# Start-up of the residual block: first image loaded and prepared in two row groups, first products gated per half, warm-up matmul dropped

A Trainium2 kernel in raw Bass, reviewed for correctness before it was run.

## The reference

~~~python
import numpy as np
import jax
import jax.numpy as jnp
def _softmax(x, axis=-1):
    return jax.nn.softmax(x, axis=axis)
def _gelu(x):
    return jax.nn.gelu(x, approximate=True)
def _silu(x):
    return jax.nn.silu(x)
def _sigmoid(x):
    return jax.nn.sigmoid(x)
def _layernorm(x, axis=-1, eps=1e-05):
    m = jnp.mean(x, axis=axis, keepdims=True)
    v = jnp.var(x, axis=axis, keepdims=True)
    return (x - m) / jnp.sqrt(v + eps)
def _scatter_add(tgt, idx, src, axis=0):
    return tgt.at[idx].add(src)
def _segment_sum(src, seg, n):
    return jax.ops.segment_sum(src, seg, n)
kernel_name = 'mk_conv_seq_d1_conv_nchw256_r4_f70084'
def setup_inputs(seed: int=0):
    np.random.seed(seed)
    _w = jnp.asarray
    def _rec_inputs():
        import jax
        import jax.numpy as jnp
        _gk = jax.random.key(seed)
        x = -0.0002091 + 1 * jax.random.normal(jax.random.fold_in(_gk, 1), (32, 64, 56, 56), jnp.float32)
        return x
    x = _rec_inputs()
    def _L0_conv_setup():
        import jax, jax.numpy as jnp
        import numpy as np
        EPS = 1e-05
        def _conv3x3(x, w, stride=1):
            return jax.lax.conv_general_dilated(x, w, window_strides=(stride, stride), padding=((1, 1), (1, 1)), dimension_numbers=('NCHW', 'OIHW', 'NCHW'))
        def _bn(x, gamma, beta, mean, var):
            inv = gamma * jax.lax.rsqrt(var + EPS)
            return x * inv[None, :, None, None] + (beta - mean * inv)[None, :, None, None]
        key = jax.random.key(seed)
        ks = jax.random.split(key, 11)
        N, C, H, W = (32, 64, 56, 56)
        x = jax.random.normal(ks[0], (N, C, H, W), dtype=jnp.float32)
        fan = C * 9
        w1 = jax.random.normal(ks[1], (C, C, 3, 3), dtype=jnp.float32) / np.sqrt(fan)
        w2 = jax.random.normal(ks[2], (C, C, 3, 3), dtype=jnp.float32) / np.sqrt(fan)
        g1 = jax.random.uniform(ks[3], (C,), dtype=jnp.float32, minval=0.5, maxval=1.5)
        b1 = jax.random.normal(ks[4], (C,), dtype=jnp.float32) * 0.1
        m1 = jax.random.normal(ks[5], (C,), dtype=jnp.float32) * 0.1
        v1 = jax.random.uniform(ks[6], (C,), dtype=jnp.float32, minval=0.5, maxval=1.5)
        g2 = jax.random.uniform(ks[7], (C,), dtype=jnp.float32, minval=0.5, maxval=1.5)
        b2 = jax.random.normal(ks[8], (C,), dtype=jnp.float32) * 0.1
        m2 = jax.random.normal(ks[9], (C,), dtype=jnp.float32) * 0.1
        v2 = jax.random.uniform(ks[10], (C,), dtype=jnp.float32, minval=0.5, maxval=1.5)
        return {'x': x, 'w1': w1, 'g1': g1, 'b1': b1, 'm1': m1, 'v1': v1, 'w2': w2, 'g2': g2, 'b2': b2, 'm2': m2, 'v2': v2}
    _L0_conv_all = _L0_conv_setup()
    _L0_conv_in = {k: v for k, v in _L0_conv_all.items() if k in ('w1', 'g1', 'b1', 'm1', 'v1', 'w2', 'g2', 'b2', 'm2', 'v2')}
    del _L0_conv_all
    return {'x': x, 'L0_conv_w1': _L0_conv_in['w1'], 'L0_conv_g1': _L0_conv_in['g1'], 'L0_conv_b1': _L0_conv_in['b1'], 'L0_conv_m1': _L0_conv_in['m1'], 'L0_conv_v1': _L0_conv_in['v1'], 'L0_conv_w2': _L0_conv_in['w2'], 'L0_conv_g2': _L0_conv_in['g2'], 'L0_conv_b2': _L0_conv_in['b2'], 'L0_conv_m2': _L0_conv_in['m2'], 'L0_conv_v2': _L0_conv_in['v2']}
def reference(x, L0_conv_w1, L0_conv_g1, L0_conv_b1, L0_conv_m1, L0_conv_v1, L0_conv_w2, L0_conv_g2, L0_conv_b2, L0_conv_m2, L0_conv_v2):
    import jax
    import jax.numpy as jnp
    def _L0_conv_ref(x, w1, g1, b1, m1, v1, w2, g2, b2, m2, v2):
        import jax, jax.numpy as jnp
        import numpy as np
        EPS = 1e-05
        def _conv3x3(x, w, stride=1):
            return jax.lax.conv_general_dilated(x, w, window_strides=(stride, stride), padding=((1, 1), (1, 1)), dimension_numbers=('NCHW', 'OIHW', 'NCHW'))
        def _bn(x, gamma, beta, mean, var):
            inv = gamma * jax.lax.rsqrt(var + EPS)
            return x * inv[None, :, None, None] + (beta - mean * inv)[None, :, None, None]
        identity = x
        out = jax.nn.relu(_bn(_conv3x3(x, w1, stride=1), g1, b1, m1, v1))
        out = _bn(_conv3x3(out, w2, stride=1), g2, b2, m2, v2)
        return jax.nn.relu(out + identity)
    def _gn(v, G=32, eps=1e-05):
        B_, C_, H_, W_ = v.shape
        g = v.reshape(B_, G, C_ // G, H_, W_)
        m = jnp.mean(g, axis=(2, 3, 4), keepdims=True)
        s = jnp.var(g, axis=(2, 3, 4), keepdims=True)
        return ((g - m) / jnp.sqrt(s + eps)).reshape(v.shape)
    def _ln_c(v, eps=1e-06):
        m = jnp.mean(v, axis=1, keepdims=True)
        s = jnp.var(v, axis=1, keepdims=True)
        return (v - m) / jnp.sqrt(s + eps)
    def _ln_t(v, eps=1e-05):
        m = jnp.mean(v, axis=-1, keepdims=True)
        s = jnp.var(v, axis=-1, keepdims=True)
        return (v - m) / jnp.sqrt(s + eps)
    def _to_tokens(v):
        B_, C_, H_, W_ = v.shape
        return v.reshape(B_, C_, H_ * W_).transpose(0, 2, 1)
    def _from_tokens(t, like):
        B_, C_, H_, W_ = like.shape
        return t.transpose(0, 2, 1).reshape(B_, C_, H_, W_)
    x = _L0_conv_ref(x, L0_conv_w1, L0_conv_g1, L0_conv_b1, L0_conv_m1, L0_conv_v1, L0_conv_w2, L0_conv_g2, L0_conv_b2, L0_conv_m2, L0_conv_v2)
    return x
_drawn_inputs = setup_inputs
def setup_inputs(seed=0):
    import zlib
    import numpy as np
    out = dict(_drawn_inputs(seed))
    spreads = {}
    factors = {}
    for name, (base, spread) in spreads.items():
        noise = np.random.default_rng([zlib.crc32(name.encode()), seed]).standard_normal(out[name].shape)
        drawn = base * np.exp(spread * noise) if base else spread * noise
        out[name] = jnp.asarray(drawn.astype(out[name].dtype))
    for name, factor in factors.items():
        out[name] = (out[name] * factor).astype(out[name].dtype)
    return out
~~~

## The kernel before

This version passed the check below.

~~~python
from contextlib import ExitStack
import concourse.bass as bass
from concourse import mybir
F32 = mybir.dt.float32
F32R = mybir.dt.float32r
ALU = mybir.AluOpType
ACT = mybir.ActivationFunctionType
EPS = 1e-5
XBUFS = 2
ROWS, COLUMNS = 56, 56
TBUFS = 4
X_BLOCKS = ((0, 0, 1, 0), (0, 1, 0, 0), (0, 1, 1, 1), (1, 0, 0, 1), (1, 0, 1, 2), (1, 1, 0, 2))
HID_BLOCKS = ((0, 0, 0, 1), (0, 0, 1, 0), (0, 1, 0, 0), (1, 0, 1, 2), (1, 1, 0, 2), (1, 1, 1, 1))
OUTER = {1: {3: 0, 0: 1}, 2: {3: 0, 0: 1}}
WARM_UP = 1
EVEN, ODD, SUM_T1, SUM_T2 = range(4)
def residual_block(nc, x, w1, w2, params, out):
    N, _, C, _ = x.shape
    H, W = ROWS, COLUMNS
    P = 2 * C
    NQ = H // 2
    NP = NQ + 1
    WQ = W // 2
    assert P == 128 and N % 4 == 0 and N > 8
    HALF1 = ((0, (NP + 1) // 2), ((NP + 1) // 2, NP))
    HALF2 = ((0, NQ // 2), (NQ // 2, NQ))
    MAXN = HALF1[0][1] * WQ
    HPLANE = NP * (WQ + 1) + 1
    XPLANE = NQ * (WQ + 1) + 1
    RUN = NQ * (WQ + 1)
    with ExitStack() as ctx:
        def sb(name, shape, dt=F32):
            return ctx.enter_context(nc.sbuf_tensor(name, shape, dt))
        def sem(name):
            return ctx.enter_context(nc.semaphore(name))
        x_sb = sb("x_sb", [P, XBUFS, 2 * (XPLANE + 1)])
        x_outer = sb("x_outer", [P, 2, RUN])
        x_inner = sb("x_inner", [P, TBUFS, 2, RUN])
        x_hi = sb("x_hi", [P, 2, 4, NQ, WQ], F32R)
        x_lo = sb("x_lo", [P, 2, 4, NQ, WQ], F32R)
        hidden = sb("hidden", [P, 2 * (HPLANE + 1)])
        t_inner = sb("t_inner", [P, 2, NP, WQ])
        t_outer = sb("t_outer", [P, 2, NP, WQ])
        ti_hi = sb("ti_hi", [P, 2, NP, WQ], F32R)
        ti_lo = sb("ti_lo", [P, 2, NP, WQ], F32R)
        h_hi = sb("h_hi", [P, 2, 2, NP, WQ], F32R)
        h_lo = sb("h_lo", [P, 2, 2, NP, WQ], F32R)
        z = sb("z", [P, 2, 2, MAXN])
        out_sb = sb("out_sb", [P, 2, 2, (NQ // 2) * WQ])
        spare = {1: z[:].rearrange("p h s r -> p (h s r)"), 2: out_sb[:].rearrange("p h s r -> p (h s r)")}
        w_raw = {conv: spare[conv][:, 0:6 * P].rearrange("p (k f c) -> p k f c", k=3, f=2) for conv in (1, 2)}
        w_sum = {conv: spare[conv][:, 6 * P:8 * P].rearrange("p (f c) -> p f c", f=2) for conv in (1, 2)}
        COLS = 2 + C
        bn = sb("bn", [P, 2 * COLS + 4])
        gamma = bn[:, COLS:2 * COLS]
        var = sb("var", [P, COLS])
        inv = sb("inv", [P, COLS])
        tmp = sb("tmp", [P, COLS])
        half_inv = sb("half_inv", [P, COLS])
        bias = sb("bias", [P, 2])
        wmat = {1: sb("w1_mat", [P, 4, 2, P]), 2: sb("w2_mat", [P, 4, 2, P])}
        w_hi = {1: sb("w1_hi", [P, 4, 2, P], F32R), 2: sb("w2_hi", [P, 4, 2, P], F32R)}
        w_lo = {1: sb("w1_lo", [P, 4, 2, P], F32R), 2: sb("w2_lo", [P, 4, 2, P], F32R)}
        psum = ctx.enter_context(nc.psum_tensor("psum", [P, 2, 4, 512], F32))
        x_in = [sem(f"x_in{i}") for i in range(XBUFS)]
        w_in = {1: sem("w1_in"), 2: sem("w2_in")}
        bn_in = sem("bn_in")
        zeroed = sem("zeroed")
        bits_set = sem("bits_set")
        bn_step = sem("bn_step")
        var_ready = sem("var_ready")
        std_ready = sem("std_ready")
        recip_ready = sem("recip_ready")
        newton = sem("newton")
        bias_ready = sem("bias_ready")
        w2_scaled = sem("w2_scaled")
        prep = {1: sem("prep1"), 2: sem("prep2")}
        outer_taps = {1: sem("outer_taps1"), 2: sem("outer_taps2")}
        whi_ready = {1: sem("whi1"), 2: sem("whi2")}
        wlo_ready = {1: sem("wlo1"), 2: sem("wlo2")}
        first_sum = sem("first_sum")
        even_in = [sem(f"even_in{i}") for i in range(TBUFS)]
        summed = [sem(f"summed{i}") for i in range(TBUFS)]
        tx_ready = {"inner": sem("tx_inner"), "outer": sem("tx_outer")}
        xhi_ready = {"inner": sem("xhi_inner"), "outer": sem("xhi_outer")}
        xlo_ready = {"inner": sem("xlo_inner"), "outer": sem("xlo_outer")}
        th_ready, hhi_ready, hlo_ready = (
            {which: sem(f"{what}_{which}") for which in ("t1", "t2", "outer")} for what in ("th", "hhi", "hlo"))
        inner = {1: sem("inner1"), 2: sem("inner2")}
        z_ready = {1: sem("z1_ready"), 2: sem("z2_ready")}
        res_ready = sem("res_ready")
        joined = {1: sem("joined1"), 2: sem("joined2")}
        outer = {1: sem("outer1"), 2: sem("outer2")}
        hidden_ready = sem("hidden_ready")
        out_ready = sem("out_ready")
        stored = [sem("stored_a"), sem("stored_b")]
        last_bank, last_copy = sem("last_bank"), sem("last_copy")
        x_rows = x.rearrange("n p c r -> n (p c) r")
        out_rows = out.rearrange("n p c s (h r) -> n (p c) h s r", h=2)
        hid_data = hidden[:, 0:2 * (HPLANE + 1)].rearrange("p (s r) -> p s r", s=2)[:, :, 0:NP * (WQ + 1)] \
            .rearrange("p s (r c) -> p s r c", c=WQ + 1)
        hid_cols = hidden[:, 0:2 * HPLANE].rearrange("p (s r) -> p s r", s=2)[:, :, 0:NP * (WQ + 1)] \
            .rearrange("p s (r c) -> p s r c", c=WQ + 1)
        def wait(eng, semaphore, value):
            if isinstance(value, int) and value <= 0:
                return
            eng.wait_ge(semaphore, value)
        def run(eng, step):
            for s in (0, 1):
                step(s, s % 4)
            with eng.Fori(0, (N - 8) // 4) as turn:
                for k in range(4):
                    step(turn * 4 + (2 + k), (2 + k) % 4)
            for s in range(N - 6, N + 2):
                step(s, s % 4)
        def is_step(s, number):
            return isinstance(s, int) and s == number
        def there_is(s, image):
            return not isinstance(s, int) or 0 <= image < N
        def chain(eng, semaphore):
            done = [0]
            def after(ins):
                done[0] += 1
                ins.then_inc(semaphore, 1)
                eng.wait_ge(semaphore, done[0])
            return after
        def double_inner_filters(eng, conv, after):
            w, mat, total = w_raw[conv], wmat[conv], w_sum[conv]
            after(eng.tensor_tensor(total, w[:, 0], w[:, 2], ALU.add))
            eng.tensor_tensor(mat[:, 2], total, w[:, 1], ALU.subtract).then_inc(prep[conv], 1)
            eng.tensor_tensor(mat[:, 1], total, w[:, 1], ALU.add).then_inc(prep[conv], 1)
        def double_outer_filters(conv):
            nc.scalar.activation(wmat[conv][:, 0], w_raw[conv][:, 0], ACT.Copy, scale=2.0)
            nc.scalar.activation(wmat[conv][:, 3], w_raw[conv][:, 2], ACT.Copy,
                                 scale=-2.0).then_inc(outer_taps[conv], 1)
        def high_weights(conv):
            nc.scalar.wait_ge(prep[conv], 3)
            nc.scalar.wait_ge(outer_taps[conv], 1)
            nc.scalar.activation(w_hi[conv][:], wmat[conv][:], ACT.Copy).then_inc(whi_ready[conv], 1)
        def low_weights(eng, conv):
            eng.wait_ge(whi_ready[conv], 1)
            eng.tensor_tensor(w_lo[conv][:], wmat[conv][:], w_hi[conv][:].bitcast(F32),
                              ALU.subtract).then_inc(wlo_ready[conv], 1)
        def landed(n, k):
            return (n - k) * (16 // TBUFS) + (16 if k else 0)
        def runs(cells, first, step):
            return cells[:, first:first + 2 * step].rearrange("p (s r) -> p s r", s=2)[:, :, 0:RUN]
        def x_full(which, k):
            full, places = (x_outer[:], slice(0, 2)) if which == "outer" else (x_inner[:, k], slice(2, 4))
            return full.rearrange("p s (j c) -> p s j c", c=WQ + 1)[:, :, :, 0:WQ], places
        def x_part(t, k, places):
            return t[:, k % 2, places]
        def until(n, k):
            return (n - k % 2) * 8 + 16
        def hidden_rows(half):
            return slice(0, NP) if half is None else slice(*HALF1[half])
        def hidden_parts(which, b, half=None):
            rows = hidden_rows(half)
            if which != "outer":
                i = ("t1", "t2").index(which)
                return t_inner[:, i, rows], ti_hi[:, i, rows], ti_lo[:, i, rows]
            return t_outer[:, :, rows], h_hi[:, b, :, rows], h_lo[:, b, :, rows]
        def split_of_x(which, n):
            return n - 1 if which == "outer" else n
        def splits(which, n):
            return n + 1 if which == "outer" else n
        def before_conv2(n):
            return (2, n - 1) if isinstance(n, int) and n == N - 1 else (1, n + 1)
        def load(eng, n, k):
            eng.dma_start(x_sb[:, k % XBUFS, :], x_rows[n]).then_inc(x_in[k % XBUFS], 16)
        block = ctx.enter_context(nc.Block())
        @block.sync
        def _(sp):
            def store(n, half):
                if is_step(n, N - 1) and half == 1:
                    for side in range(2):
                        sp.wait_ge(last_copy, side + 1)
                        sp.dma_start(out_rows[n][:, half, side:side + 1],
                                     out_sb[:, half, side:side + 1]).then_inc(stored[half], 16)
                    return
                wait(sp, out_ready, 2 * n + half + 1)
                sp.dma_start(out_rows[n][:, half], out_sb[:, half]).then_inc(stored[half], 16)
            def load_even(n, k):
                sp.dma_start(x_inner[:, k, 0], x_rows[n][:, 0:RUN]).then_inc(even_in[k], 16)
            sp.dma_start(w_raw[1], w1).then_inc(w_in[1], 16)
            load(sp, 0, 0)
            load_even(1, 1)
            sp.dma_start(w_raw[2], w2).then_inc(w_in[2], 16)
            load(sp, 1, 1)
            load_even(2, 2)
            def step(s, k):
                if not isinstance(s, int) or 0 <= s < N - 2:
                    wait(sp, tx_ready["outer"], s + 3 - XBUFS)
                    load(sp, s + 2, k + 2)
                if there_is(s, s - 2):
                    store(s - 2, 0)
                    store(s - 2, 1)
                if not isinstance(s, int) or 0 <= s < N - 3:
                    wait(sp, res_ready, 2 * s)
                    load_even(s + 3, (k + 3) % 4)
            run(sp, step)
            for half in range(2):
                sp.wait_ge(stored[half], 16 * (N + half))
        @block.gpsimd
        def _(pool):
            nc.gpsimd.memset(hidden[:, 0:MAXN], 0.0).then_inc(zeroed, 1)
            nc.gpsimd.memset(hidden[:, MAXN:], 0.0).then_inc(zeroed, 1)
            def add_odd(n, k):
                pool.wait_ge(even_in[k], landed(n, k))
                odd = x_rows[n][:, XPLANE + 1:XPLANE + 1 + RUN]
                pool.dma_start(x_inner[:, k, 0], odd, accum_op=ALU.add).then_inc(summed[k], 16)
            add_odd(1, 1)
            after = chain(pool, bn_step)
            pool.wait_ge(newton, 4)
            after(pool.tensor_tensor(inv[:], inv[:], gamma, ALU.mult))
            pool.tensor_scalar(half_inv[:], inv[:], 0.5, None, ALU.mult)
            after(pool.tensor_tensor(bias[:], bn[:, 2 * COLS + 2:], inv[:, 0:2], ALU.mult))
            pool.tensor_tensor(bias[:], bn[:, 2 * COLS:2 * COLS + 2], bias[:], ALU.subtract).then_inc(bias_ready, 1)
            def step(s, k):
                if there_is(s, s + 2):
                    add_odd(s + 2, (k + 2) % 4)
            run(pool, step)
        @block.vector
        def _(dve):
            def norm():
                after = chain(dve, newton)
                dve.wait_ge(std_ready, 1)
                nc.vector.reciprocal(inv[:], inv[:]).then_inc(recip_ready, 1)
                dve.wait_ge(recip_ready, 1)
                after(nc.vector.tensor_tensor(tmp[:], inv[:], inv[:], ALU.mult))
                after(nc.vector.tensor_tensor(tmp[:], tmp[:], var[:], ALU.mult))
                after(nc.vector.tensor_scalar(tmp[:], tmp[:], -0.5, 1.5, ALU.mult, ALU.add))
                after(nc.vector.tensor_tensor(inv[:], inv[:], tmp[:], ALU.mult))
            def scale_filters_2():
                dve.wait_ge(w_in[2], 16)
                dve.wait_ge(bn_step, 2)
                part = w_raw[2].rearrange("p k f (s c) -> p (k f) s c", c=C)
                scale = half_inv[:, 2:].unsqueeze(1).unsqueeze(1).broadcast_to((P, 6, 2, C))
                nc.vector.tensor_tensor(part, part, scale, ALU.mult).then_inc(w2_scaled, 1)
            def first_x():
                dve.wait_ge(x_in[0], 16)
                cells = runs(x_sb[:, 0], 0, XPLANE + 1).rearrange("p s (j c) -> p s j c", c=WQ + 1)
                planes = x_full("inner", 0)[0]
                nc.vector.tensor_tensor(planes[:, 1], cells[:, 1, :, 0:WQ], cells[:, 0, :, 0:WQ],
                                        ALU.subtract).then_inc(tx_ready["inner"], 1)
                nc.vector.tensor_tensor(planes[:, 0], cells[:, 0, :, 0:WQ], cells[:, 1, :, 0:WQ],
                                        ALU.add).then_inc(first_sum, 1)
                cells = x_sb[:, 0, 0:2 * XPLANE].rearrange("p (s r) -> p s r", s=2)[:, :, 0:RUN] \
                    .rearrange("p s (j c) -> p s j c", c=WQ + 1)
                nc.vector.tensor_tensor(t_outer[:, :, 0:NQ], cells[:, :, :, 0:WQ], cells[:, :, :, 1:WQ + 1],
                                        ALU.subtract).then_inc(tx_ready["outer"], 1)
            dve.wait_ge(w_in[1], 16)
            double_inner_filters(dve, 1, chain(dve, prep[1]))
            dve.wait_ge(bn_in, 16)
            nc.vector.tensor_scalar(var[:], bn[:, 0:COLS], EPS, None, ALU.add).then_inc(var_ready, 1)
            first_x()
            norm()
            def difference_x(n, k):
                dve.wait_ge(x_in[k % XBUFS], until(n, k))
                wait(dve, res_ready, 2 * (n - TBUFS) + 2)
                cells = runs(x_sb[:, k % XBUFS], 0, XPLANE + 1).rearrange("p s (j c) -> p s j c", c=WQ + 1)
                nc.vector.tensor_tensor(x_full("inner", k)[0][:, 1], cells[:, 1, :, 0:WQ], cells[:, 0, :, 0:WQ],
                                        ALU.subtract).then_inc(tx_ready["inner"], 1)
            def outer_x(n, k):
                if is_step(n, 2):
                    dve.wait_ge(outer[1], 4)
                wait(dve, xlo_ready["outer"], n - 2)
                cells = x_sb[:, k % XBUFS]
                nc.vector.tensor_tensor(x_outer[:], runs(cells, 0, XPLANE), runs(cells, 1, XPLANE),
                                        ALU.subtract).then_inc(tx_ready["outer"], 1)
            def split_x(which, n, k):
                full, places = x_full(which, k)
                dve.wait_ge(xhi_ready[which], split_of_x(which, n))
                nc.vector.tensor_tensor(x_part(x_lo, k, places), full,
                                        x_part(x_hi, k, places).bitcast(F32),
                                        ALU.subtract).then_inc(xlo_ready[which], 1)
            def join(conv, n, half, before):
                r0, r1 = (HALF1, HALF2)[conv - 1][half]
                width = (r1 - r0) * WQ
                dve.wait_ge(z_ready[conv], 2 * n + half + 1)
                dve.wait_ge(inner[conv], 2 * (2 * n + half) + 2)
                wait(dve, *((hidden_ready if before[0] == 1 else out_ready), 2 * before[1] + half + 1))
                t1 = psum[:, half, SUM_T1, 0:width].unsqueeze(1).broadcast_to((P, 2, width))
                nc.vector.tensor_tensor(psum[:, half, EVEN:ODD + 1, 0:width], t1, z[:, half, :, 0:width],
                                        ALU.add).then_inc(joined[conv], 1)
            def sum_hidden(n, half=None):
                rows = hidden_rows(half)
                dve.wait_ge(hidden_ready, 2 * n + (2 if half is None else half + 1))
                if not isinstance(n, int) or n < 2:
                    wait(dve, inner[2], 4 * n)
                nc.vector.tensor_tensor(t_inner[:, 0, rows], hid_data[:, 0, rows, 0:WQ], hid_data[:, 1, rows, 0:WQ],
                                        ALU.add).then_inc(th_ready["t1"], 1)
            def difference_hidden(n, half=None):
                rows = hidden_rows(half)
                wait(dve, hlo_ready["t2"], n - 1)
                nc.vector.tensor_tensor(t_inner[:, 1, rows], hid_data[:, 1, rows, 0:WQ], hid_data[:, 0, rows, 0:WQ],
                                        ALU.subtract).then_inc(th_ready["t2"], 1)
            def outer_hidden(n, half=None):
                rows = hidden_rows(half)
                if is_step(n, 0):
                    dve.wait_ge(hidden_ready, 2)
                if is_step(n, N - 1):
                    dve.wait_ge(hidden_ready, 2 * n + half + 1)
                wait(dve, hlo_ready["outer"], n)
                nc.vector.tensor_tensor(t_outer[:, :, rows], hid_cols[:, :, rows, 0:WQ],
                                        hid_cols[:, :, rows, 1:WQ + 1], ALU.subtract).then_inc(th_ready["outer"], 1)
            def split_hidden(which, n, b, half=None):
                full, hi, lo = hidden_parts(which, b, half)
                dve.wait_ge(hhi_ready[which], splits(which, n) + (half or 0))
                nc.vector.tensor_tensor(lo, full, hi.bitcast(F32), ALU.subtract).then_inc(hlo_ready[which], 1)
            def step(s, k):
                ahead, now, last = there_is(s, s + 1), there_is(s, s), there_is(s, s - 1)
                ka, kl = (k + 1) % 4, (k + 3) % 4
                if is_step(s, N):
                    sum_hidden(N - 1, 0)
                    difference_hidden(N - 1, 0)
                    outer_hidden(N - 1, 0)
                    join(2, N - 2, 1, before_conv2(N - 2))
                    outer_hidden(N - 1, 1)
                    sum_hidden(N - 1, 1)
                    difference_hidden(N - 1, 1)
                    split_hidden("t1", N - 1, kl % 2, 0)
                    split_hidden("t2", N - 1, kl % 2, 0)
                    split_hidden("outer", N - 1, kl % 2, 0)
                    split_hidden("t1", N - 1, kl % 2, 1)
                    split_hidden("t2", N - 1, kl % 2, 1)
                    split_hidden("outer", N - 1, kl % 2, 1)
                    join(2, N - 1, 0, before_conv2(N - 1))
                    return
                if is_step(s, 0):
                    join(1, 0, 0, (2, -2))
                    low_weights(dve, 1)
                    difference_x(1, 1)
                    join(1, 0, 1, (2, -2))
                    outer_x(1, 1)
                    split_x("inner", 1, 1)
                    scale_filters_2()
                    dve.wait_ge(w2_scaled, 1)
                    double_inner_filters(dve, 2, chain(dve, prep[2]))
                    return
                if is_step(s, 1):
                    sum_hidden(0)
                    join(1, 1, 0, (2, -1))
                    outer_hidden(0)
                    difference_hidden(0)
                    difference_x(2, 2)
                    low_weights(dve, 2)
                    join(1, 1, 1, (2, -1))
                    split_hidden("outer", 0, 0)
                    split_x("inner", 2, 2)
                    join(2, 0, 0, before_conv2(0))
                    outer_x(2, 2)
                    return
                if ahead:
                    difference_x(s + 1, ka)
                if last:
                    sum_hidden(s - 1)
                    difference_hidden(s - 1)
                if there_is(s, s - 2):
                    join(2, s - 2, 1, before_conv2(s - 2))
                if last:
                    outer_hidden(s - 1)
                if now:
                    split_x("outer", s, k)
                    join(1, s, 0, (2, s - 2))
                if last:
                    split_hidden("t1", s - 1, kl % 2)
                    split_hidden("t2", s - 1, kl % 2)
                    split_hidden("outer", s - 1, kl % 2)
                if now:
                    join(1, s, 1, (2, s - 2))
                if ahead:
                    outer_x(s + 1, ka)
                    split_x("inner", s + 1, ka)
                if last:
                    join(2, s - 1, 0, before_conv2(s - 1))
            run(dve, step)
        @block.scalar
        def _(act):
            act.dma_start(bn[:], params).then_inc(bn_in, 16)
            act.wait_ge(w_in[1], 16)
            double_outer_filters(1)
            act.wait_ge(var_ready, 1)
            nc.scalar.activation(inv[:], var[:], ACT.Sqrt).then_inc(std_ready, 1)
            high_weights(1)
            def high_x(which, n, k):
                full, places = x_full(which, k)
                if which == "inner":
                    act.wait_ge(summed[k], landed(n, k))
                act.wait_ge(tx_ready[which], n + 1)
                wait(act, outer[1], 2 * (n - 1))
                nc.scalar.activation(x_part(x_hi, k, places), full, ACT.Copy).then_inc(xhi_ready[which], 1)
            def residual(n, k, half):
                j0, j1 = HALF2[half]
                width = (j1 - j0) * WQ
                before = before_conv2(n)
                act.wait_ge(joined[before[0]], 2 * before[1] + half + 1)
                for i, bank, share in ((0, SUM_T1, 0.5), (1, SUM_T2, -0.5)):
                    ins = nc.scalar.activation(psum[:, half, bank, 0:width].rearrange("p (j q) -> p j q", q=WQ),
                                               x_full("inner", k)[0][:, i, j0:j1], ACT.Copy, scale=share)
                ins.then_inc(res_ready, 1)
            def high_hidden(which, n, b, half=None):
                full, hi, _ = hidden_parts(which, b, half)
                act.wait_ge(th_ready[which], n + 1 + (half or 0))
                wait(act, *((inner[2], 4 * n) if which != "outer" else (outer[2], 2 * (n - 1))))
                nc.scalar.activation(hi, full, ACT.Copy).then_inc(hhi_ready[which], 1)
            def copy_sum(conv, n, half):
                r0, r1 = (HALF1, HALF2)[conv - 1][half]
                width = (r1 - r0) * WQ
                act.wait_ge(inner[conv], 2 * (2 * n + half) + 1)
                t2 = psum[:, half, SUM_T2, 0:width]
                if conv == 1:
                    nc.scalar.activation(z[:, half, 0, 0:width], t2, ACT.Copy)
                    ins = nc.scalar.activation(z[:, half, 1, 0:width], t2, ACT.Copy, scale=-1.0)
                else:
                    nc.scalar.activation(z[:, half, 0, 0:width], t2, ACT.Identity, bias=bias[:, 1:2])
                    ins = nc.scalar.activation(z[:, half, 1, 0:width], t2, ACT.Identity, bias=bias[:, 1:2],
                                               scale=-1.0)
                ins.then_inc(z_ready[conv], 1)
            def relu(rows, pairs, sums):
                return nc.scalar.activation(hid_data[rows, :, pairs, 0:WQ], sums[rows], ACT.Relu,
                                            bias=bias[rows, 0:1], scale=half_inv[rows, 0:1])
            def relu_hidden(n, half):
                k0, k1 = HALF1[half]
                act.wait_ge(outer[1], 2 * n + half + 1)
                wait(act, th_ready["outer"], n)
                if is_step(n, 1):
                    act.wait_ge(th_ready["t1"], 1)
                    act.wait_ge(th_ready["t2"], 1)
                src = psum[:, half, EVEN:ODD + 1, 0:(k1 - k0) * WQ].rearrange("p s (r q) -> p s r q", q=WQ)
                if half == 0:
                    relu(slice(0, C), 0, src[:, :, 0, :])
                    relu(slice(0, P), slice(1, k1), src[:, :, 1:, :]).then_inc(hidden_ready, 1)
                else:
                    end = k1 - k0 - 1
                    relu(slice(C, P), NP - 1, src[:, :, end, :])
                    relu(slice(0, P), slice(k0, NP - 1), src[:, :, 0:end, :]).then_inc(hidden_ready, 1)
            def relu_out(n, half):
                j0, j1 = HALF2[half]
                if is_step(n, N - 1) and half == 1:
                    act.wait_ge(stored[half], 16 * n)
                    for side in range(2):
                        act.wait_ge(last_bank, side + 1)
                        nc.scalar.activation(out_sb[:, half, side], psum[:, half, EVEN + side, 0:(j1 - j0) * WQ],
                                             ACT.Relu).then_inc(last_copy, 1)
                    return
                act.wait_ge(outer[2], 2 * n + half + 1)
                wait(act, stored[half], 16 * n)
                nc.scalar.activation(out_sb[:, half], psum[:, half, EVEN:ODD + 1, 0:(j1 - j0) * WQ],
                                     ACT.Relu).then_inc(out_ready, 1)
            def step(s, k):
                ahead, now, last = there_is(s, s + 1), there_is(s, s), there_is(s, s - 1)
                ka, kl = (k + 1) % 4, (k + 3) % 4
                if is_step(s, N):
                    residual(N - 1, kl, 0)
                    high_hidden("t1", N - 1, kl % 2, 0)
                    high_hidden("t2", N - 1, kl % 2, 0)
                    high_hidden("outer", N - 1, kl % 2, 0)
                    high_hidden("t1", N - 1, kl % 2, 1)
                    high_hidden("t2", N - 1, kl % 2, 1)
                    residual(N - 1, kl, 1)
                    relu_out(N - 2, 0)
                    high_hidden("outer", N - 1, kl % 2, 1)
                    copy_sum(2, N - 1, 0)
                    relu_out(N - 2, 1)
                    copy_sum(2, N - 1, 1)
                    return
                if is_step(s, 0):
                    copy_sum(1, 0, 0)
                    copy_sum(1, 0, 1)
                    high_x("inner", 1, 1)
                    act.wait_ge(bias_ready, 1)
                    act.wait_ge(zeroed, 2)
                    relu_hidden(0, 0)
                    relu_hidden(0, 1)
                    return
                if is_step(s, 1):
                    copy_sum(1, 1, 0)
                    copy_sum(1, 1, 1)
                    act.wait_ge(w2_scaled, 1)
                    double_outer_filters(2)
                    residual(0, 0, 0)
                    high_weights(2)
                    high_hidden("outer", 0, 0)
                    high_x("inner", 2, 2)
                    relu_hidden(1, 0)
                    residual(0, 0, 1)
                    copy_sum(2, 0, 0)
                    relu_hidden(1, 1)
                    copy_sum(2, 0, 1)
                    return
                if now:
                    high_x("outer", s, k)
                if last:
                    high_hidden("t1", s - 1, kl % 2)
                if now:
                    copy_sum(1, s, 0)
                if last:
                    high_hidden("t2", s - 1, kl % 2)
                if there_is(s, s - 2):
                    relu_out(s - 2, 0)
                if last:
                    high_hidden("outer", s - 1, kl % 2)
                    residual(s - 1, kl, 0)
                if now:
                    copy_sum(1, s, 1)
                if there_is(s, s - 2):
                    relu_out(s - 2, 1)
                if ahead:
                    high_x("inner", s + 1, ka)
                if now:
                    relu_hidden(s, 0)
                if last:
                    residual(s - 1, kl, 1)
                    copy_sum(2, s - 1, 0)
                if now:
                    relu_hidden(s, 1)
                if last:
                    copy_sum(2, s - 1, 1)
            run(act, step)
        @block.tensor
        def _(pe):
            def sum_products(conv, half, i, bank, passes, onto):
                r0, r1 = (HALF1, HALF2)[conv - 1][half]
                width = (r1 - r0) * WQ
                whole = 1 - half if conv == 1 else 0
                todo = [(far, t, w) for far in (whole, 1 - whole) for t, w in passes]
                for at, (far, t, w) in enumerate(todo):
                    j0, j1 = r0 + far, r1 + far
                    skipped = 0
                    if conv == 1:
                        skipped = max(1 - j0, 0)
                        j0, j1 = max(j0, 1) - 1, min(j1, NQ + 1) - 1
                    first = skipped * WQ
                    sums = psum[:, half, bank, first:first + (j1 - j0) * WQ].rearrange("p (r q) -> p r q", q=WQ)
                    ins = nc.tensor.matmul(sums, w[:, i, far, :], t[:, j0:j1, 0:WQ],
                                           start=not onto and at == 0, stop=at == len(todo) - 1,
                                           skip_group_check=onto)
                return ins
            def whole_passes(conv, i, image=0):
                if conv == 2:
                    return ((t_inner[:, i - 1], wmat[2]),)
                if i in (1, 2):
                    return ((x_inner[:, 0, i - 1].rearrange("p (j c) -> p j c", c=WQ + 1), wmat[1]),)
                if image:
                    return ((x_outer[:, OUTER[1][i]].rearrange("p (j c) -> p j c", c=WQ + 1), wmat[1]),)
                return ((t_outer[:, OUTER[1][i]], wmat[1]),)
            def passes_of(conv, i, b):
                if conv == 1:
                    place = (OUTER[1] | {1: 2, 2: 3})[i]
                    hi, lo = x_hi[:, b, place], x_lo[:, b, place]
                elif i in (1, 2):
                    hi, lo = ti_hi[:, i - 1], ti_lo[:, i - 1]
                else:
                    hi, lo = h_hi[:, b, OUTER[2][i]], h_lo[:, b, OUTER[2][i]]
                return (hi, w_hi[conv]), (hi, w_lo[conv]), (lo, w_hi[conv])
            def inner_products_2(n, half, more=0):
                first = is_step(n, 0)
                if first:
                    pe.wait_ge(th_ready["t1"], 1)
                    pe.wait_ge(th_ready["t2"], 1)
                else:
                    pe.wait_ge(hlo_ready["t1"], n + more)
                    pe.wait_ge(hlo_ready["t2"], n + more)
                pe.wait_ge(res_ready, 2 * n + half + 1)
                sum_products(2, half, 2, SUM_T2, whole_passes(2, 2) if first else passes_of(2, 2, 0),
                             True).then_inc(inner[2], 1)
                sum_products(2, half, 1, SUM_T1, whole_passes(2, 1) if first else passes_of(2, 1, 0),
                             True).then_inc(inner[2], 1)
            def outer_products(conv, n, b, half):
                pe.wait_ge(joined[conv], 2 * n + half + 1)
                for i, bank in ((0, EVEN), (3, ODD)):
                    first = conv == 1 and (is_step(n, 0) or is_step(n, 1))
                    passes = whole_passes(1, i, n) if first else passes_of(conv, i, b)
                    ins = sum_products(conv, half, i, bank, passes, True)
                    if conv == 2 and half == 1 and is_step(n, N - 1):
                        ins.then_inc(last_bank, 1)
                if not (conv == 2 and half == 1 and is_step(n, N - 1)):
                    ins.then_inc(outer[conv], 1)
            pe.wait_ge(zeroed, 1)
            for half in range(2):
                for bank in (EVEN, ODD):
                    nc.tensor.matmul(psum[:, half, bank, 0:MAXN], hidden[:, 0:P], hidden[:, 0:MAXN],
                                     start=True, stop=True).then_inc(bits_set, 1)
            for _ in range(WARM_UP):
                nc.tensor.matmul(psum[:, 1, ODD, 0:MAXN], hidden[:, 0:P], hidden[:, 0:MAXN],
                                 start=True, stop=True).then_inc(bits_set, 1)
            def step(s, k):
                now, last, store = there_is(s, s), there_is(s, s - 1), there_is(s, s - 2)
                if is_step(s, N):
                    for half in range(2):
                        outer_products(2, N - 2, k % 2, half)
                    for half in range(2):
                        inner_products_2(N - 1, half, half)
                    return
                if is_step(s, 0):
                    pe.wait_ge(prep[1], 2)
                    pe.wait_ge(tx_ready["inner"], 1)
                    for half in range(2):
                        sum_products(1, half, 2, SUM_T2, whole_passes(1, 2), False).then_inc(inner[1], 1)
                        if half == 0:
                            pe.wait_ge(prep[1], 3)
                            pe.wait_ge(first_sum, 1)
                        sum_products(1, half, 1, SUM_T1, whole_passes(1, 1), False).then_inc(inner[1], 1)
                    pe.wait_ge(outer_taps[1], 1)
                    pe.wait_ge(tx_ready["outer"], 1)
                    for half in range(2):
                        outer_products(1, 0, 0, half)
                    pe.wait_ge(wlo_ready[1], 1)
                    return
                if is_step(s, 1):
                    pe.wait_ge(xlo_ready["inner"], 1)
                    for half in range(2):
                        for i, bank in ((2, SUM_T2), (1, SUM_T1)):
                            sum_products(1, half, i, bank, passes_of(1, i, 1), False).then_inc(inner[1], 1)
                    pe.wait_ge(tx_ready["outer"], 2)
                    for half in range(2):
                        outer_products(1, 1, 1, half)
                        if half == 0:
                            pe.wait_ge(prep[2], 3)
                        inner_products_2(0, half)
                    pe.wait_ge(wlo_ready[2], 1)
                    return
                for half in range(2):
                    if now:
                        pe.wait_ge(xlo_ready["inner"], s)
                        wait(pe, joined[2], 2 * (s - 2) + half + 1)
                        for i, bank in ((2, SUM_T2), (1, SUM_T1)):
                            sum_products(1, half, i, bank, passes_of(1, i, k % 2), False).then_inc(inner[1], 1)
                    if store:
                        pe.wait_ge(hlo_ready["outer"], s if is_step(s, N + 1) else s - 1)
                        outer_products(2, s - 2, k % 2, half)
                for half in range(2):
                    if now:
                        pe.wait_ge(xlo_ready["outer"], s - 1)
                        outer_products(1, s, k % 2, half)
                    if last:
                        inner_products_2(s - 1, half)
            run(pe, step)
def kernel(**inputs):
    import numpy as np
    import concourse.bacc as bacc
    from concourse.bass_utils import run_bass_kernel_spmd
    given = {name: np.asarray(a) for name, a in inputs.items()}
    batch, channels, height, width = given["x"].shape
    planes = np.transpose(given["x"].reshape(batch, channels, height // 2, 2, width // 2, 2), (0, 3, 1, 5, 2, 4))
    even = np.pad(planes[:, :, :, 0], ((0, 0),) * 4 + ((0, 1),)).reshape(batch, 2, channels, -1)
    odd = np.pad(planes[:, :, :, 1], ((0, 0),) * 4 + ((1, 0),)).reshape(batch, 2, channels, -1)
    between = ((0, 0),) * 3
    arrays = {"x": np.concatenate([np.pad(even, between + ((0, 1),)), np.pad(odd, between + ((0, 3),))], axis=3)}
    for layer, blocks in ((1, X_BLOCKS), (2, HID_BLOCKS)):
        w = np.transpose(given[f"L0_conv_w{layer}"], (1, 2, 3, 0))
        placed = np.zeros((2, channels, 3, 2, 2, channels), w.dtype)
        for far, ki, mo, kh in blocks:
            placed[ki, :, :, far, mo, :] = w[:, kh]
        arrays[f"w{layer}"] = placed.reshape(2 * channels, 3, 2, 2 * channels)
    def columns(name):
        two = np.stack([given[f"L0_conv_{name}{layer}"] for layer in (1, 2)], axis=1)
        return np.concatenate([two, two])
    def row(name):
        return np.broadcast_to(given[f"L0_conv_{name}2"], (2 * channels, channels))
    arrays["params"] = np.concatenate([columns("v"), row("v"), columns("g"), row("g"), columns("b"), columns("m")],
                                      axis=1)
    nc = bacc.Bacc("TRN2", target_bir_lowering=False, num_devices=1)
    dram = {name: nc.dram_tensor(f"{name}_dram", a.shape, mybir.dt.from_np(a.dtype), kind="ExternalInput").ap()
             for name, a in arrays.items()}
    out = nc.dram_tensor("out_dram", (batch, 2, channels, 2, height * width // 4), F32, kind="ExternalOutput").ap()
    residual_block(nc, dram["x"], dram["w1"], dram["w2"], dram["params"], out)
    result = run_bass_kernel_spmd(nc, [{f"{name}_dram": a for name, a in arrays.items()}], core_ids=[0])
    found = result.results[0]["out_dram"].reshape(batch, 2, channels, 2, height // 2, width // 2)
    return np.ascontiguousarray(np.transpose(found, (0, 2, 4, 1, 5, 3))).reshape(batch, channels, height, width)
~~~

## The change

The change shortens the start of the kernel. Image 0 is fetched in two row groups, the first ahead of the filters, so that VectorE can form the inner sum and difference of the upper 15 rows while the rest is still arriving. TensorE then starts the upper half of the first convolution as soon as those rows are ready and takes the lower half afterwards. The extra warm-up matmul is removed, and the load counts for the even buffer are raised by 16 to cover the additional transfer.

~~~diff
--- before.py
+++ after.py
@@ -11,9 +11,8 @@
 TBUFS = 4
 X_BLOCKS = ((0, 0, 1, 0), (0, 1, 0, 0), (0, 1, 1, 1), (1, 0, 0, 1), (1, 0, 1, 2), (1, 1, 0, 2))
 HID_BLOCKS = ((0, 0, 0, 1), (0, 0, 1, 0), (0, 1, 0, 0), (1, 0, 1, 2), (1, 1, 0, 2), (1, 1, 1, 1))
 OUTER = {1: {3: 0, 0: 1}, 2: {3: 0, 0: 1}}
-WARM_UP = 1
 EVEN, ODD, SUM_T1, SUM_T2 = range(4)
 def residual_block(nc, x, w1, w2, params, out):
     N, _, C, _ = x.shape
     H, W = ROWS, COLUMNS
@@ -27,8 +26,9 @@
     MAXN = HALF1[0][1] * WQ
     HPLANE = NP * (WQ + 1) + 1
     XPLANE = NQ * (WQ + 1) + 1
     RUN = NQ * (WQ + 1)
+    SPLIT = HALF1[0][1] * (WQ + 1)
     with ExitStack() as ctx:
         def sb(name, shape, dt=F32):
             return ctx.enter_context(nc.sbuf_tensor(name, shape, dt))
         def sem(name):
@@ -77,9 +77,9 @@
         prep = {1: sem("prep1"), 2: sem("prep2")}
         outer_taps = {1: sem("outer_taps1"), 2: sem("outer_taps2")}
         whi_ready = {1: sem("whi1"), 2: sem("whi2")}
         wlo_ready = {1: sem("wlo1"), 2: sem("wlo2")}
-        first_sum = sem("first_sum")
+        first_difference, first_sum = sem("first_difference"), sem("first_sum")
         even_in = [sem(f"even_in{i}") for i in range(TBUFS)]
         summed = [sem(f"summed{i}") for i in range(TBUFS)]
         tx_ready = {"inner": sem("tx_inner"), "outer": sem("tx_outer")}
         xhi_ready = {"inner": sem("xhi_inner"), "outer": sem("xhi_outer")}
@@ -150,9 +150,9 @@
             return full.rearrange("p s (j c) -> p s j c", c=WQ + 1)[:, :, :, 0:WQ], places
         def x_part(t, k, places):
             return t[:, k % 2, places]
         def until(n, k):
-            return (n - k % 2) * 8 + 16
+            return (n - k % 2) * 8 + 16 + (0 if k % 2 else 16)
         def hidden_rows(half):
             return slice(0, NP) if half is None else slice(*HALF1[half])
         def hidden_parts(which, b, half=None):
             rows = hidden_rows(half)
@@ -181,10 +181,14 @@
                 wait(sp, out_ready, 2 * n + half + 1)
                 sp.dma_start(out_rows[n][:, half], out_sb[:, half]).then_inc(stored[half], 16)
             def load_even(n, k):
                 sp.dma_start(x_inner[:, k, 0], x_rows[n][:, 0:RUN]).then_inc(even_in[k], 16)
+            def load_rows(rows):
+                halves = [t.rearrange("p (s r) -> p s r", s=2)[:, :, rows] for t in (x_sb[:, 0], x_rows[0])]
+                sp.dma_start(*halves).then_inc(x_in[0], 16)
+            load_rows(slice(0, SPLIT))
             sp.dma_start(w_raw[1], w1).then_inc(w_in[1], 16)
-            load(sp, 0, 0)
+            load_rows(slice(SPLIT, XPLANE + 1))
             load_even(1, 1)
             sp.dma_start(w_raw[2], w2).then_inc(w_in[2], 16)
             load(sp, 1, 1)
             load_even(2, 2)
@@ -236,25 +240,28 @@
                 dve.wait_ge(bn_step, 2)
                 part = w_raw[2].rearrange("p k f (s c) -> p (k f) s c", c=C)
                 scale = half_inv[:, 2:].unsqueeze(1).unsqueeze(1).broadcast_to((P, 6, 2, C))
                 nc.vector.tensor_tensor(part, part, scale, ALU.mult).then_inc(w2_scaled, 1)
-            def first_x():
-                dve.wait_ge(x_in[0], 16)
+            def first_inner(place, rows, semaphore):
                 cells = runs(x_sb[:, 0], 0, XPLANE + 1).rearrange("p s (j c) -> p s j c", c=WQ + 1)
-                planes = x_full("inner", 0)[0]
-                nc.vector.tensor_tensor(planes[:, 1], cells[:, 1, :, 0:WQ], cells[:, 0, :, 0:WQ],
-                                        ALU.subtract).then_inc(tx_ready["inner"], 1)
-                nc.vector.tensor_tensor(planes[:, 0], cells[:, 0, :, 0:WQ], cells[:, 1, :, 0:WQ],
-                                        ALU.add).then_inc(first_sum, 1)
-                cells = x_sb[:, 0, 0:2 * XPLANE].rearrange("p (s r) -> p s r", s=2)[:, :, 0:RUN] \
-                    .rearrange("p s (j c) -> p s j c", c=WQ + 1)
-                nc.vector.tensor_tensor(t_outer[:, :, 0:NQ], cells[:, :, :, 0:WQ], cells[:, :, :, 1:WQ + 1],
-                                        ALU.subtract).then_inc(tx_ready["outer"], 1)
+                left, right, op = (0, 1, ALU.add) if place == 0 else (1, 0, ALU.subtract)
+                nc.vector.tensor_tensor(x_full("inner", 0)[0][:, place, rows], cells[:, left, rows, 0:WQ],
+                                        cells[:, right, rows, 0:WQ], op).then_inc(semaphore, 1)
+            upper, lower = slice(0, HALF1[0][1]), slice(HALF1[0][1], NQ)
+            dve.wait_ge(x_in[0], 16)
+            first_inner(1, upper, first_difference)
+            first_inner(0, upper, first_sum)
             dve.wait_ge(w_in[1], 16)
             double_inner_filters(dve, 1, chain(dve, prep[1]))
             dve.wait_ge(bn_in, 16)
             nc.vector.tensor_scalar(var[:], bn[:, 0:COLS], EPS, None, ALU.add).then_inc(var_ready, 1)
-            first_x()
+            dve.wait_ge(x_in[0], 32)
+            first_inner(1, lower, tx_ready["inner"])
+            first_inner(0, lower, first_sum)
+            cells = x_sb[:, 0, 0:2 * XPLANE].rearrange("p (s r) -> p s r", s=2)[:, :, 0:RUN] \
+                .rearrange("p s (j c) -> p s j c", c=WQ + 1)
+            nc.vector.tensor_tensor(t_outer[:, :, 0:NQ], cells[:, :, :, 0:WQ], cells[:, :, :, 1:WQ + 1],
+                                    ALU.subtract).then_inc(tx_ready["outer"], 1)
             norm()
             def difference_x(n, k):
                 dve.wait_ge(x_in[k % XBUFS], until(n, k))
                 wait(dve, res_ready, 2 * (n - TBUFS) + 2)
@@ -581,11 +588,8 @@
             for half in range(2):
                 for bank in (EVEN, ODD):
                     nc.tensor.matmul(psum[:, half, bank, 0:MAXN], hidden[:, 0:P], hidden[:, 0:MAXN],
                                      start=True, stop=True).then_inc(bits_set, 1)
-            for _ in range(WARM_UP):
-                nc.tensor.matmul(psum[:, 1, ODD, 0:MAXN], hidden[:, 0:P], hidden[:, 0:MAXN],
-                                 start=True, stop=True).then_inc(bits_set, 1)
             def step(s, k):
                 now, last, store = there_is(s, s), there_is(s, s - 1), there_is(s, s - 2)
                 if is_step(s, N):
                     for half in range(2):
@@ -594,14 +598,14 @@
                         inner_products_2(N - 1, half, half)
                     return
                 if is_step(s, 0):
                     pe.wait_ge(prep[1], 2)
-                    pe.wait_ge(tx_ready["inner"], 1)
                     for half in range(2):
+                        pe.wait_ge((first_difference, tx_ready["inner"])[half], 1)
                         sum_products(1, half, 2, SUM_T2, whole_passes(1, 2), False).then_inc(inner[1], 1)
                         if half == 0:
                             pe.wait_ge(prep[1], 3)
-                            pe.wait_ge(first_sum, 1)
+                        pe.wait_ge(first_sum, half + 1)
                         sum_products(1, half, 1, SUM_T1, whole_passes(1, 1), False).then_inc(inner[1], 1)
                     pe.wait_ge(outer_taps[1], 1)
                     pe.wait_ge(tx_ready["outer"], 1)
                     for half in range(2):
~~~

## The check

The check is the build for the chip, then a run in the instruction-level simulator with its race detector on. The run must end, and the outputs must be finite and agree with the reference within bounds. The ways it can end:

A. it passes
B. a data race: two accesses to the same memory (SBUF, PSUM or DRAM) that nothing orders, a PSUM bank conflict among them
C. a semaphore race: a wait that different increments can meet, or an increment or clear that is not ordered with a wait and can change what the wait sees
D. deadlock or hang: instructions wait on each other for ever, whether the build finds the cycle, the simulator stops, or the run times out
E. NaN or inf turns up in an output or on the way
F. wrong values: finite, but they differ from the reference by more than the check allows
G. a read of memory that was never written or still holds another tile's data, or an access out of bounds
H. the build refuses the kernel: no space, an operand or instruction that the hardware rules do not allow, or a check of the builder such as low-precision accumulation
I. the chip stops the program with an error

## The review, before the run

**Shapes and rows.** `NP` = 29 and `HALF1` = ((0,15),(15,29)), so `SPLIT` = 15·29 = 435. Each plane is `XPLANE + 1` = 814 cells and a row of x is 1628 cells, so the `s=2` view fits both sides of the DMA. The first load brings cells 0..434 of each plane, and `upper` reads at most 14·29+27 = 433. The second load brings 435..813. The operand order in `first_inner` matches the old add and subtract.

**TensorE, image 0.** Half 0 reads rows 0..14 (far=1) and 0..13 (far=0), all in `upper`. Half 1 reads 14..27 and 15..27. It waits for `tx_ready["inner"]` and `first_sum` 2, and row 14 is already covered by half 0's waits. `first_sum` is raised only by VectorE, in order. Safe.

**w_raw[1] under z.** This needs care. `inner[1]` can now reach 1 before `mat[:, 1]` has been formed, because `first_difference` precedes `double_inner_filters`. `copy_sum(1, 0, 0)` writes `z`, which holds `w_raw[1]` and `w_sum[1]`. ScalarE first runs `high_weights(1)`, whose `nc.scalar.wait_ge(prep[conv], 3)` covers the last VectorE read. ScalarE's own reads are covered by the `outer_taps` wait. Closed.

**Warm-up removal.** Nothing waits on `bits_set`. The four `start=True` matmuls still set the bits in EVEN and ODD. Safe.

**Reuse of x_sb[:, 0].** `load(sp, 2, ..)` waits for `tx_ready["outer"]` ≥ 1. That is raised by the last VectorE read of the slot, after `wait_ge(x_in[0], 32)`. `until(2, 2)` = 16+16+16 = 48 = 32+16, and image 30 gives 272 = 17·16. Odd slots are unchanged, with `until(1, 1)` = 16. The counts are right.

**Overlap of the second load with the early reads.** The bytes are disjoint in both planes. The old kernel already relies on such strided disjointness, in `sum_hidden(N - 1, 0)` beside `relu_hidden(N - 1, 1)`.

**Deadlock.** SP issues both halves and w1 without waiting, and VectorE's waits follow that order. No cycle.

**The least trusted place: x_in[0].** `load_rows(slice(0, SPLIT))` and `load_rows(slice(SPLIT, XPLANE + 1))` both end in `then_inc(x_in[0], 16)`. SP issues the second with only the w1 DMA between them and no wait on the first. VectorE then does `dve.wait_ge(x_in[0], 16)` and reads the upper rows.

The Trainium skill's page "DMA: Bandwidth & Descriptors" says a DMA's 16 is a count of separate engine completions. It says DMAs from one issuer do not complete in FIFO order, and that two in-flight DMAs sharing a semaphore can fill each other's count. Here 10 increments from the first load and 6 from the second make 16 while part of the upper rows is still in flight. The second load finishing first makes 16 as well. So the wait at 16 can be met by different increments and does not prove that the first load landed. The wait at 32 is sound, because it is the full total.

The rest of the kernel avoids this shape. It has `x_in` per slot, `even_in` and `summed` per buffer, and `stored_a` and `stored_b` per half. The one pair of DMAs that shares a count, the last two side stores, is waited for only at the total `16 * (N + half)`. A separate semaphore for the first row group would remove the ambiguity.

A detector that tracks semaphores should report the ambiguous wait. One that tracks only memory might call it a data race on `x_sb[:, 0]`. If same-queue DMAs are treated as ordered, the version passes, since the values are otherwise right.

Chances: A 20%, B 9%, C 65%, D 1%, E 0.5%, F 2%, G 1%, H 1%, I 0.5%.

Forecast: C

## The result

The version failed with a semaphore race.

~~~text
SemaphoreRace: DVE (I-334) waits for semaphore $100 x_in0 >= 16, which can be met by SP (I-52) (incremented it to 16) and also by SP (I-54) (incremented it to 32): on hardware the wait may pass after either.
~~~

## The repair

A later version passed the same check. Against the failing version:

~~~diff
--- before.py
+++ after.py
@@ -63,6 +63,7 @@
         w_lo = {1: sb("w1_lo", [P, 4, 2, P], F32R), 2: sb("w2_lo", [P, 4, 2, P], F32R)}
         psum = ctx.enter_context(nc.psum_tensor("psum", [P, 2, 4, 512], F32))
         x_in = [sem(f"x_in{i}") for i in range(XBUFS)]
+        x_top_in = sem("x_top_in")
         w_in = {1: sem("w1_in"), 2: sem("w2_in")}
         bn_in = sem("bn_in")
         zeroed = sem("zeroed")
@@ -151,7 +152,7 @@
         def x_part(t, k, places):
             return t[:, k % 2, places]
         def until(n, k):
-            return (n - k % 2) * 8 + 16 + (0 if k % 2 else 16)
+            return (n - k % 2) * 8 + 16
         def hidden_rows(half):
             return slice(0, NP) if half is None else slice(*HALF1[half])
         def hidden_parts(which, b, half=None):
@@ -182,12 +183,12 @@
                 sp.dma_start(out_rows[n][:, half], out_sb[:, half]).then_inc(stored[half], 16)
             def load_even(n, k):
                 sp.dma_start(x_inner[:, k, 0], x_rows[n][:, 0:RUN]).then_inc(even_in[k], 16)
-            def load_rows(rows):
+            def load_rows(rows, semaphore):
                 halves = [t.rearrange("p (s r) -> p s r", s=2)[:, :, rows] for t in (x_sb[:, 0], x_rows[0])]
-                sp.dma_start(*halves).then_inc(x_in[0], 16)
-            load_rows(slice(0, SPLIT))
+                sp.dma_start(*halves).then_inc(semaphore, 16)
+            load_rows(slice(0, SPLIT), x_top_in)
             sp.dma_start(w_raw[1], w1).then_inc(w_in[1], 16)
-            load_rows(slice(SPLIT, XPLANE + 1))
+            load_rows(slice(SPLIT, XPLANE + 1), x_in[0])
             load_even(1, 1)
             sp.dma_start(w_raw[2], w2).then_inc(w_in[2], 16)
             load(sp, 1, 1)
@@ -247,14 +248,14 @@
                 nc.vector.tensor_tensor(x_full("inner", 0)[0][:, place, rows], cells[:, left, rows, 0:WQ],
                                         cells[:, right, rows, 0:WQ], op).then_inc(semaphore, 1)
             upper, lower = slice(0, HALF1[0][1]), slice(HALF1[0][1], NQ)
-            dve.wait_ge(x_in[0], 16)
+            dve.wait_ge(x_top_in, 16)
             first_inner(1, upper, first_difference)
             first_inner(0, upper, first_sum)
             dve.wait_ge(w_in[1], 16)
             double_inner_filters(dve, 1, chain(dve, prep[1]))
             dve.wait_ge(bn_in, 16)
             nc.vector.tensor_scalar(var[:], bn[:, 0:COLS], EPS, None, ALU.add).then_inc(var_ready, 1)
-            dve.wait_ge(x_in[0], 32)
+            dve.wait_ge(x_in[0], 16)
             first_inner(1, lower, tx_ready["inner"])
             first_inner(0, lower, first_sum)
             cells = x_sb[:, 0, 0:2 * XPLANE].rearrange("p (s r) -> p s r", s=2)[:, :, 0:RUN] \
~~~

## Which parts matter

Each of these was run through the same check:

- the repair without its part at lines 250 to 250 (from `dve.wait_ge(x_in[0], 16)`) of the failing version: passed the check
- the repair without its part at lines 154 to 154 (from `return (n - k % 2) * 8 + 16 + (0 if k % 2 else 16)`) of the failing version: deadlocked ("DeadlockException: Deadlock detected! / simulate(): machine quiescent with 23 timeline(s) still parked — deadlock: /   core 0 I-1723: parked on DeviceAcquire { device: Engine { engine: PE, component: WAIT_STAGE }, role: OTHER, parts: DeviceParts { mask: 65535, mode: 0 } }")
- the repair without its part at lines 185 to 190 (from `def load_rows(rows):`) of the failing version: deadlocked ("DeadlockException: Deadlock detected! / simulate(): machine quiescent with 22 timeline(s) still parked — deadlock: /   core 0 I-1655: parked on SemWait { wait: SyncWait { sync_type: semaphore, id: 115, ant_name: Some("prep1"), wait_mode: sem_ge_imm, wait_value: Some(2), wait_reg: None }, receive_overhead_ns: 12 }")
- the repair without its part at lines 257 to 257 (from `dve.wait_ge(x_in[0], 32)`) of the failing version: deadlocked ("DeadlockException: Deadlock detected! / simulate(): machine quiescent with 35 timeline(s) still parked — deadlock: /   core 0 I-1663: parked on DeviceAcquire { device: Engine { engine: PE, component: WAIT_STAGE }, role: OTHER, parts: DeviceParts { mask: 65535, mode: 0 } }")
- only the part of the repair at lines 66 to 66 (from `w_in = {1: sem("w1_in"), 2: sem("w2_in")}`) of the failing version: failed with a semaphore race, as before
- only the part of the repair at lines 154 to 154 (from `return (n - k % 2) * 8 + 16 + (0 if k % 2 else 16)`) of the failing version: failed with a semaphore race, as before

## Why

**The fault.** Two loads of image 0 raise one semaphore, and a wait sits between their totals. Both calls, `load_rows(slice(0, SPLIT))` and `load_rows(slice(SPLIT, XPLANE + 1))`, end in `sp.dma_start(*halves).then_inc(x_in[0], 16)`. SP issues the first, then the w1 load, then the second, and waits for nothing in between.

VectorE then executes `dve.wait_ge(x_in[0], 16)` and reads the upper rows. With both loads in flight, the value 16 does not say which load delivered it. The tool says this: `x_in0 >= 16` "can be met by SP (I-52) (incremented it to 16) and also by SP (I-54) (incremented it to 32)".

Before the change, `load(sp, 0, 0)` was the only increment of `x_in[0]` until VectorE had consumed image 0, so 16 had one source. The later wait at 32 does not have the fault. It is the full total of both loads, and image 2's load, which would add more, waits for `tx_ready["outer"]`, raised after that wait.

**The repair.** The first load gets its own semaphore `x_top_in`, and `x_in[0]` is left with one increment for image 0. The runs of parts sort the lines:

- The `load_rows` part (185 to 190) moves the first load off `x_in[0]` and so removes the ambiguity. Without it `x_top_in` is never raised. VectorE stops at `dve.wait_ge(x_top_in, 16)`, before `double_inner_filters`, so the parked wait for `prep1` ≥ 2 is never met.
- The change of 32 to 16 (257) follows from it. Left at 32, VectorE needs image 2's load. That load waits for `tx_ready["outer"]` ≥ 1, which VectorE raises only after this wait. The run deadlocked.
- `until` (154) follows from it too. Left unrepaired, `until(2, 2)` is 48 while image 2's load brings `x_in[0]` to 32. The next 16 come from image 4's load, which needs `tx_ready["outer"]` ≥ 3. VectorE raises that in `outer_x(2, 2)`, after `difference_x(2, 2)`. The run deadlocked, and this part alone left the race in place.
- The declaration (66) is needed for the name, and alone it changes nothing.
- The wait at 250 was not needed for the check. Left as `dve.wait_ge(x_in[0], 16)`, it is met only by the second load, and the run passed.

So what ends the report is that the two loads no longer share a count. With the wait at 250 as well, the repair is a full cure: the upper rows are guarded by their own load's completion, and VectorE need not wait for the lower rows.

**Not settled.** In the variant without 250, nothing waits on `x_top_in`, and the upper rows rest on the order of two loads from one issuer. The check accepted that, but the runs do not show by what rule. A single wait for 32 before the upper rows should also remove the ambiguity, at the cost of the overlap (not run).

## On a chip

It can do harm on a chip: the Trainium skill's page "DMA: Bandwidth & Descriptors" says that two DMAs in flight on one semaphore can fill each other's count, and that stale partitions were observed on trn2 this way. Here an engine that has finished both loads adds 2, so the count can reach 16 while another engine's share of the upper rows is missing, and VectorE would form image 0's inner sum and difference from old bytes. No chip run of this kernel is shown, so how often it would happen is open.

## The review in hindsight

The review forecast C, and the tool reported that fault at that wait. The deciding step was to put the two `then_inc(x_in[0], 16)` beside `dve.wait_ge(x_in[0], 16)` and ask which increments can make 16: "10 increments from the first load and 6 from the second make 16". It also separated the sound wait at 32 from the unsound one at 16, and its proposed cure, a separate semaphore for the first row group, is what the repair does.

One sentence is too strong: "The second load finishing first makes 16 as well." Both transfers have 128 partitions outermost, so by the skill's rule each uses all 16 engines, and an engine's increment lands only after its earlier writes. A full count from the second load alone would then imply that the first had landed. The mixed count is the real danger.

The hedge that the version passes "If same-queue DMAs are treated as ordered" did not hold for the shared count. The run without the part at 250, though, shows that the check does accept data covered only by a later load's completion.

## What to carry to other kernels

When one load is split in two so that work can start on the first piece, look at whether both pieces raise the same semaphore and whether any wait lies below their combined total. While both pieces can be in flight, such a wait can be met by increments of either. Give the piece waited for early its own semaphore, or wait only for the total, and in either case check that no other increment of that semaphore can arrive before the wait is met. Then recompute every later threshold on the old semaphore: two of the partial repairs deadlocked because one count was left 16 too high.
